# Split the residual combine between the Vector and Pool engines, with per-batch semaphores and the 0.25 factor moved into the expert result copy

A Trainium2 kernel in raw Bass, reviewed for correctness before it was run.

## The reference

~~~python
import numpy as np
import jax
import jax.numpy as jnp
def _softmax(x, axis=-1):
    return jax.nn.softmax(x, axis=axis)
def _gelu(x):
    return jax.nn.gelu(x, approximate=True)
def _silu(x):
    return jax.nn.silu(x)
def _sigmoid(x):
    return jax.nn.sigmoid(x)
def _layernorm(x, axis=-1, eps=1e-05):
    m = jnp.mean(x, axis=axis, keepdims=True)
    v = jnp.var(x, axis=axis, keepdims=True)
    return (x - m) / jnp.sqrt(v + eps)
def _scatter_add(tgt, idx, src, axis=0):
    return tgt.at[idx].add(src)
def _segment_sum(src, seg, n):
    return jax.ops.segment_sum(src, seg, n)
kernel_name = 'mk_macaron_d1_jaxref_r8_92c561'
def setup_inputs(seed: int=0):
    np.random.seed(seed)
    _w = jnp.asarray
    def _L0_attn_setup():
        import jax, jax.numpy as jnp
        import numpy as np
        B, L, D_INNER, N_STATE, DT_RANK = (2, 128, 256, 16, 64)
        key = jax.random.key(seed)
        k0, k1, k2, k3 = jax.random.split(key, 4)
        x = jax.random.normal(k0, (B, L, D_INNER), dtype=jnp.float32)
        W_x = jax.random.normal(k1, (DT_RANK + 2 * N_STATE, D_INNER), dtype=jnp.float32) * 0.02
        W_dt = jax.random.uniform(k2, (D_INNER, DT_RANK), minval=-0.1, maxval=0.1, dtype=jnp.float32)
        inv_dt_min = float(np.log(np.expm1(0.001)))
        inv_dt_max = float(np.log(np.expm1(0.1)))
        b_dt = jax.random.uniform(k3, (D_INNER,), minval=inv_dt_min, maxval=inv_dt_max, dtype=jnp.float32)
        A_log = jnp.log(jnp.broadcast_to(jnp.arange(1, N_STATE + 1, dtype=jnp.float32), (D_INNER, N_STATE)))
        D = jnp.ones((D_INNER,), dtype=jnp.float32)
        return {'x': x, 'W_x': W_x, 'W_dt': W_dt, 'b_dt': b_dt, 'A_log': A_log, 'D': D}
    _L0_attn_in = _L0_attn_setup()
    def _L0_ffn_setup():
        import jax, jax.numpy as jnp
        import numpy as np
        SEQ, BS, D, F, E = (128, 2, 256, 256, 8)
        key = jax.random.key(seed)
        ks = jax.random.split(key, 8)
        s = 0.02
        return {'hidden_states': jax.random.normal(ks[0], (SEQ, BS, D), jnp.float32), 'router_w': jax.random.normal(ks[1], (D, E), jnp.float32) * s, 'gate_w': jax.random.normal(ks[2], (E, D, F), jnp.float32) * s, 'up_w': jax.random.normal(ks[3], (E, D, F), jnp.float32) * s, 'down_w': jax.random.normal(ks[4], (E, F, D), jnp.float32) * s, 'shared_gate_w': jax.random.normal(ks[5], (D, F), jnp.float32) * s, 'shared_up_w': jax.random.normal(ks[6], (D, F), jnp.float32) * s, 'shared_down_w': jax.random.normal(ks[7], (F, D), jnp.float32) * s}
    _L0_ffn_in = _L0_ffn_setup()
    _d = {'L0_attn_x': _L0_attn_in['x'], 'L0_attn_W_x': _L0_attn_in['W_x'], 'L0_attn_W_dt': _L0_attn_in['W_dt'], 'L0_attn_b_dt': _L0_attn_in['b_dt'], 'L0_attn_A_log': _L0_attn_in['A_log'], 'L0_attn_D': _L0_attn_in['D'], 'L0_ffn_router_w': _L0_ffn_in['router_w'], 'L0_ffn_gate_w': _L0_ffn_in['gate_w'], 'L0_ffn_up_w': _L0_ffn_in['up_w'], 'L0_ffn_down_w': _L0_ffn_in['down_w'], 'L0_ffn_shared_gate_w': _L0_ffn_in['shared_gate_w'], 'L0_ffn_shared_up_w': _L0_ffn_in['shared_up_w'], 'L0_ffn_shared_down_w': _L0_ffn_in['shared_down_w']}
    _x0 = _d['L0_attn_x']
    _d['L0_attn_x'] = jax.random.normal(jax.random.fold_in(jax.random.key(seed), 1), (4, 512, 256), dtype=_x0.dtype)
    del _x0
    return _d
def reference(L0_attn_x, L0_attn_W_x, L0_attn_W_dt, L0_attn_b_dt, L0_attn_A_log, L0_attn_D, L0_ffn_router_w, L0_ffn_gate_w, L0_ffn_up_w, L0_ffn_down_w, L0_ffn_shared_gate_w, L0_ffn_shared_up_w, L0_ffn_shared_down_w):
    def _L0_attn_ref(x, W_x, W_dt, b_dt, A_log, D):
        import jax, jax.numpy as jnp
        import numpy as np
        B, L, D_INNER, N_STATE, DT_RANK = (2, 128, 256, 16, 64)
        R = W_dt.shape[1]
        N = A_log.shape[1]
        x_proj = x @ W_x.T
        dt_x, Bm, Cm = jnp.split(x_proj, [R, R + N], axis=-1)
        dt = jax.nn.softplus(dt_x @ W_dt.T + b_dt)
        A = -jnp.exp(A_log)
        dA = jnp.exp(jnp.einsum('bld,dn->bldn', dt, A))
        dBx = jnp.einsum('bld,bln,bld->bldn', dt, Bm, x)
        def step(h, inp):
            dA_t, dBx_t, C_t = inp
            h = dA_t * h + dBx_t
            y_t = jnp.einsum('bdn,bn->bd', h, C_t)
            return (h, y_t)
        h0 = jnp.zeros((x.shape[0], x.shape[2], N), dtype=jnp.float32)
        _, ys = jax.lax.scan(step, h0, (dA.swapaxes(0, 1), dBx.swapaxes(0, 1), Cm.swapaxes(0, 1)))
        y = ys.swapaxes(0, 1) + x * D
        return y
    def _L0_ffn_ref(hidden_states, router_w, gate_w, up_w, down_w, shared_gate_w, shared_up_w, shared_down_w):
        import jax, jax.numpy as jnp
        import numpy as np
        SEQ, BS, D, F, E = (128, 2, 256, 256, 8)
        S, B, Dm = hidden_states.shape
        x = hidden_states.reshape(-1, Dm)
        logits = x @ router_w
        expert_idx = jnp.argmax(logits, axis=-1)
        score = jax.nn.sigmoid(jnp.max(logits, axis=-1))
        xs = x * score[:, None]
        n_experts = router_w.shape[1]
        out = jnp.zeros_like(x)
        for e in range(n_experts):
            m = (expert_idx == e)[:, None]
            xe = jnp.where(m, xs, 0.0)
            h = jax.nn.silu(xe @ gate_w[e]) * (xe @ up_w[e])
            out = out + jnp.where(m, h @ down_w[e], 0.0)
        shared = jax.nn.silu(x @ shared_gate_w) * (x @ shared_up_w) @ shared_down_w
        return (out + shared).reshape(S, B, Dm)
    x = L0_attn_x
    x = x + 0.5 * _L0_ffn_ref(_layernorm(x, axis=-1), L0_ffn_router_w, L0_ffn_gate_w, L0_ffn_up_w, L0_ffn_down_w, L0_ffn_shared_gate_w, L0_ffn_shared_up_w, L0_ffn_shared_down_w)
    x = x + _L0_attn_ref(_layernorm(x, axis=-1), L0_attn_W_x, L0_attn_W_dt, L0_attn_b_dt, L0_attn_A_log, L0_attn_D)
    x = x + 0.5 * _L0_ffn_ref(_layernorm(x, axis=-1), L0_ffn_router_w, L0_ffn_gate_w, L0_ffn_up_w, L0_ffn_down_w, L0_ffn_shared_gate_w, L0_ffn_shared_up_w, L0_ffn_shared_down_w)
    return x
_drawn_inputs = setup_inputs
def setup_inputs(seed=0):
    import zlib
    import numpy as np
    out = dict(_drawn_inputs(seed))
    spreads = {'L0_attn_D': (1.0, 0.2)}
    factors = {'L0_attn_W_x': 4.722,
     'L0_attn_W_dt': 8.0,
     'L0_attn_b_dt': 7.197,
     'L0_attn_A_log': 6.79,
     'L0_ffn_router_w': 8.0,
     'L0_ffn_gate_w': 8.0,
     'L0_ffn_up_w': 8.0,
     'L0_ffn_down_w': 8.0,
     'L0_ffn_shared_gate_w': 4.54,
     'L0_ffn_shared_up_w': 4.483,
     'L0_ffn_shared_down_w': 4.482}
    for name, (base, spread) in spreads.items():
        noise = np.random.default_rng([zlib.crc32(name.encode()), seed]).standard_normal(out[name].shape)
        drawn = base * np.exp(spread * noise) if base else spread * noise
        out[name] = jnp.asarray(drawn.astype(out[name].dtype))
    for name, factor in factors.items():
        out[name] = (out[name] * factor).astype(out[name].dtype)
    return out
~~~

## The kernel before

This version passed the check below.

Parts that the change does not touch are left out, as marked.

~~~python
from contextlib import ExitStack
import concourse.bass as bass
from concourse import mybir
ALU = mybir.AluOpType
ACT = mybir.ActivationFunctionType
AX = mybir.AxisListType
F32 = mybir.dt.float32
BF16 = mybir.dt.bfloat16
I32 = mybir.dt.int32
U32 = mybir.dt.uint32
P = 128
LN_EPS = 1e-5
def macaron_kernel(nc, x, w_xT, w_dtT, b_dt, a_log, d_skip, router_w, gate_w, up_w, down_w,
                   sh_gate_w, sh_up_w, sh_down_w, out):
    BATCH, L, D = x.shape
    E, _, F = gate_w.shape
    R = w_dtT.shape[0]
    N = a_log.shape[1]
    KC = D // P
    LT = L // P
    GT = BATCH * LT
    TOK = GT * P
    RUNS = 2
    NR = GT + E - 1
    TS = NR + 2
    AHEAD = 2
    RING = 4
    SHARED = E
# ... lines 29 to 31 left out
    sorted_rows = [nc.dram_tensor(f"sorted_rows{r}", [NR * P, D + 1], F32, kind="Internal").ap() for r in range(RUNS)]
    sorted_tiles = [rows.rearrange("(j p) d -> p j d", p=P) for rows in sorted_rows]
    token_out = nc.dram_tensor("token_out", [TOK + NR * P, D], F32, kind="Internal").ap()
    token_out_tiles = token_out[0:TOK, :].rearrange("(t p) d -> p t d", p=P)
    with ExitStack() as ctx:
        def sb(name, shape, dt=F32):
            return ctx.enter_context(nc.sbuf_tensor(name, shape, dt))
        def sem(name):
            return ctx.enter_context(nc.semaphore(name))
        x_sb = sb("x_sb", [P, GT, D])
        xn_no = sb("xn_no", [P, GT, D + 1])
        xnT = sb("xnT", [P, KC, TOK])
# ... lines 44 to 60 left out
        zero_row = sb("zero_row", [P, D])
        neg_half = sb("neg_half", [P, LT])
        e_less = sb("e_less", [P, E])
        tile_no = sb("tile_no", [P, NR])
# ... lines 65 to 94 left out
        h_sb = sb("h_sb", [P, 2, F])
        y_sb = sb("y_sb", [P, 4, D])
        da = sb("da", [P, RING, KC, L])
        hs = sb("hs", [P, RING, KC, L])
        dbx = sb("dbx", [P, 2, KC, L])
        gs = sb("gs", [P, 2, KC, L])
        c_sb = sb("c_sb", [P, RING, L])
        xn = xn_no[:, :, 0:D]
        sh_th = hs[:, 0]
        sh_q = hs[:, 1]
        sh_h = gs
        sp_exp = xg[:].rearrange("p a d -> p (a d)").rearrange("p (k t) -> p k t", k=KC)
        sp_ln = y_sb[:].rearrange("p a d -> p (a d)").rearrange("p (k t) -> p k t", k=KC)
        rank_sb = tt[0:R, 0].rearrange("p a t -> p (a t)")
        split_r = tt[:, 1].rearrange("p a t -> p (a t)")
        mid_part = th[:].rearrange("p a f -> p (a f)").bitcast(BF16)[:, 0:L]
        bank = [ctx.enter_context(nc.psum_tensor(f"bank{i}", [P, 512], F32)) for i in range(8)]
        H = bank[0:2]
        T, Y = bank[2], bank[3]
        PB = (bank[4], H[0])
        PC = (bank[5], H[1])
        YA = bank[6:8]
        YS = bank[4:6]
        LG = [b[:, 0:GT * E].rearrange("p (i e) -> p i e", e=E) for b in (YS[0], T)]
        RANK = YS[1][:, 0:E * GT].rearrange("p (e i) -> p e i", e=E)
        COUNT = YS[1][:, E * GT:2 * E * GT].rearrange("p (e i) -> p e i", e=E)
        x_in = [sem(f"x_in{b}") for b in range(BATCH)]
        small_in = sem("small_in")
        a_log_in = sem("a_log_in")
        router_in = sem("router_in")
        shared_in = sem("shared_in")
        experts_in = sem("experts_in")
        zeros_set = sem("zeros_set")
        zeros_out = sem("zeros_out")
        consts = sem("consts")
        pool_chain = sem("pool_chain")
        dve_chain = sem("dve_chain")
        ln_stats, ln_rstd, ln_xn, ln_tp, ln_xnT = (sem(f"ln_{s}") for s in ("stats", "rstd", "xn", "tp", "xnT"))
        rt_logits, rt_top, rt_exp, rt_onehot, rt_count, rt_read, rt_slot, rt_expert, rt_scaled, rt_scattered = (
            sem(f"rt_{s}") for s in ("logits", "top", "exp", "onehot", "count", "read", "slot", "expert", "scaled",
                                     "scattered"))
        sh_gu, sh_tanh, sh_mul, sh_hidden, sh_y, sh_x = (
            sem(f"sh_{s}") for s in ("gu", "tanh", "mul", "hidden", "y", "x"))
        ff_gu, ff_tanh, ff_mul, ff_hidden, ff_tp, ff_tpc, ff_y, ff_yc = (
            sem(f"ff_{s}") for s in ("gu", "tanh", "mul", "hidden", "tp", "tpc", "y", "yc"))
        ff_in = [sem(f"ff_in{u}") for u in range(4)]
        ff_out = [sem(f"ff_out{u}") for u in range(4)]
        ids_set = sem("ids_set")
        ids_in = sem("ids_in")
        back_in = [sem(f"back_in{b}") for b in range(BATCH)]
        back_x = sem("back_x")
        a_ready = sem("a_ready")
        pj_bc, pj_hi, pj_split, pj_rank, pj_rankc, pj_z, pj_abs, pj_exp, pj_w, pj_tmp, pj_corr, pj_ln, pj_max, pj_dt, pj_dtx, pj_xd = (
            sem(f"pj_{s}") for s in ("bc", "hi", "split", "rank", "rankc", "z", "abs", "exp", "w", "tmp", "corr", "ln", "max",
                                     "dt", "dtx", "xd"))
        sc_b, sc_c, sc_cc, sc_da, sc_dbx, sc_h, sc_g, sc_tp, sc_x = (
            sem(f"sc_{s}") for s in ("b", "c", "cc", "da", "dbx", "h", "g", "tp", "x"))
        sc_last = sem("sc_last")
        done = sem("done")
        def pj_banks(b):
            return YA if b == 0 else (T, Y)
        def turn_bank(c, q):
            return Y if c == 2 and q >= 4 else (T, Y)[q % 2]
        def ring(buffer, n0, i2):
            if isinstance(i2, int):
                return buffer[:, (n0 + i2) % RING]
            base = n0 % RING
            return buffer[:, bass.ds(i2 + base if base < 2 else base - i2, 1)].squeeze(1)
        def by_dve(b, n0):
            return b == BATCH - 1 and n0 >= N - 2
        def seq(b):
            return slice((b % 2) * L, (b % 2 + 1) * L)
# ... lines 167 to 170 left out
        def _(sp):
            def rows_of(b):
                return slice(b * LT, (b + 1) * LT)
            for b in range(BATCH):
                sp.dma_start(x_sb[:, rows_of(b), :], x_rows[:, rows_of(b), :]).then_inc(x_in[b], 16)
                if b == 0:
                    sp.dma_start(w_rt[:], router_w.rearrange("(k p) e -> p k e", p=P)).then_inc(router_in, 16)
            sp.dma_start(w_gu[:, :, SHARED, 0:F], sh_gate_w.rearrange("(k p) f -> p k f", p=P)).then_inc(shared_in, 16)
            sp.dma_start(w_gu[:, :, SHARED, F:], sh_up_w.rearrange("(k p) f -> p k f", p=P)).then_inc(shared_in, 16)
            sp.dma_start(w_dn[:, :, SHARED, :], sh_down_w.rearrange("(k p) f -> p k f", p=P)).then_inc(shared_in, 16)
            def fill(r):
                sp.dma_start(sorted_tiles[r][:, :, 0:D], zero_row[:].unsqueeze(1).to_broadcast([P, NR, D])).then_inc(zeros_out, 16)
                sp.dma_start(sorted_tiles[r][:, :, D], pad_no[:].bitcast(F32), allow_slow_non_contiguous=True).then_inc(zeros_out, 16)
            sp.wait_ge(zeros_set, 1)
            sp.wait_ge(ids_set, 1)
            fill(0)
            for k in range(KC):
                for w, lo in ((gate_w, 0), (up_w, F)):
                    sp.dma_start(w_gu[:, k, 0:E, lo:lo + F],
                                 w[:, k * P:(k + 1) * P, :].rearrange("e p f -> p e f")).then_inc(experts_in, 16)
                sp.dma_start(w_dn[:, k, 0:E, :],
                             down_w[:, k * P:(k + 1) * P, :].rearrange("e p f -> p e f")).then_inc(experts_in, 16)
            sp.dma_start(w_x[:, :, 0:R], w_xT[:, 0:R].rearrange("(k p) r -> p k r", p=P)).then_inc(small_in, 16)
            for c in range(3):
                sp.dma_start(w_x[:, :, R + c * 2 * N:R + (c + 1) * 2 * N],
                             w_xT[:, R:].rearrange("(k p) r -> p k r", p=P)).then_inc(small_in, 16)
            sp.dma_start(w_dt[:], w_dtT).then_inc(small_in, 16)
            sp.dma_start(b_sb[:], b_dt).then_inc(small_in, 16)
            sp.dma_start(d_sb[:], d_skip).then_inc(small_in, 16)
            sp.dma_start(a_in[:], a_log.rearrange("(k p) n -> p k n", p=P)).then_inc(a_log_in, 16)
            def load(r, j0, i4=0):
                u = j0 % 4
                if j0 >= 4:
                    sp.wait_ge(ff_tp, TS * r + j0 - 3 + i4)
                elif r > 0:
                    sp.wait_ge(ff_tp, TS * r)
                sp.dma_start(xg[:, u, :], sorted_rows[r][bass.ds((j0 + i4) * P, P), 0:D]).then_inc(ff_in[u], 16)
            for r in range(RUNS):
                sp.wait_ge(rt_scattered, 16 * GT * (r + 1))
                for j in range(4):
                    load(r, j)
                sp.dma_start(row_token[:].bitcast(F32), sorted_tiles[r][:, :, D], allow_slow_non_contiguous=True).then_inc(ids_in, 16)
                for j in range(4, 7):
                    load(r, j)
                with nc.Fori(0, NR - 10, 4, engines=[nc.sync.engine]) as i4:
                    for j0 in range(7, 11):
                        load(r, j0, i4)
                if r == 0:
                    fill(1)
                for u in range(4):
                    sp.wait_ge(ff_out[u], 16 * uses(u) * (r + 1))
                for b in range(BATCH):
                    sp.dma_start(xn[:, rows_of(b), :], token_out_tiles[:, rows_of(b), :]).then_inc(back_in[b], 16)
            for b in range(BATCH):
                sp.wait_ge(back_x, GT + LT * (b + 1))
                sp.dma_start(out_rows[:, rows_of(b), :], x_sb[:, rows_of(b), :]).then_inc(done, 16)
            sp.wait_ge(done, 16 * BATCH)
        @block.gpsimd
        def _(pool):
            chain = [0]
            def link(ins):
                chain[0] += 1
                ins.then_inc(pool_chain, 1)
                pool.wait_ge(pool_chain, chain[0])
            nc.gpsimd.memset(zero_row[:], 0.0).then_inc(zeros_set, 1)
            nc.gpsimd.iota(pad_no[:], [[P, NR]], base=TOK, channel_multiplier=1).then_inc(ids_set, 1)
            nc.gpsimd.iota(xn_no[:, :, D].bitcast(U32), [[P, GT]], base=0, channel_multiplier=1).then_inc(ids_set, 1)
            nc.gpsimd.memset(neg_half[:], -0.5)
            nc.gpsimd.memset(ident[:], 0.0)
            nc.gpsimd.memset(before[:], 1.0)
            nc.gpsimd.memset(ones[:], 1.0)
            nc.gpsimd.memset(ones_e[:], 1.0)
            nc.gpsimd.memset(keep[:], 1.0)
            nc.gpsimd.iota(e_less[:], [[1, E]], base=-E, channel_multiplier=0, allow_small_or_imprecise_dtypes=True)
            nc.gpsimd.iota(tile_no[:], [[1, NR]], base=0, channel_multiplier=0, allow_small_or_imprecise_dtypes=True)
            nc.gpsimd.iota(tile_first[:], [[P, GT]], base=0, channel_multiplier=0, allow_small_or_imprecise_dtypes=True)
            link(nc.gpsimd.memset(pick[:], 0.0))
            nc.gpsimd.affine_select(out=ident[:], in_=ident[:], compare_op=ALU.not_equal, fill=1.0, base=0,
                                    pattern=[[-1, P]], channel_multiplier=1)
            nc.gpsimd.affine_select(out=before[:], in_=before[:], compare_op=ALU.is_gt, fill=0.0, base=0,
                                    pattern=[[1, P]], channel_multiplier=-1)
            nc.gpsimd.memset(keep[:, :, 0:1], 0.0).then_inc(consts, 1)
            for c in range(3):
                pick_step = (nc.gpsimd.affine_select(out=pick[:], in_=pick[:], compare_op=ALU.not_equal, fill=1.0, base=-32 * c,
                                             pattern=[[-1, 2 * N]], channel_multiplier=1))
                if c < 2:
                    link(pick_step)
                else:
                    pick_step.then_inc(consts, 1)
            def rstd_of(c, b):
                tiles = slice(b * LT, (b + 1) * LT)
                pool.wait_ge(ln_stats, BATCH * c + b + 1)
                link(nc.gpsimd.tensor_scalar(var_eps[:, tiles], mv[:, tiles, 1], 1.0, LN_EPS, ALU.mult, ALU.add))
                nc.gpsimd.tensor_tensor(rstd[:, tiles], var_eps[:, tiles], neg_half[:], ALU.pow).then_inc(ln_rstd, 1)
            def project_corr(b, piece):
                corr = dtx[:, :, seq(b)]
                if piece == 0:
                    pool.wait_ge(pj_w, b + 1)
                    nc.gpsimd.tensor_scalar(corr, sp_ln, 1.0, -1.0, ALU.mult, ALU.add).then_inc(pj_tmp, 1)
                elif piece == 1:
                    pool.wait_ge(pj_tmp, b + 1)
                    nc.gpsimd.tensor_tensor(corr, corr, sp_exp, ALU.subtract).then_inc(pj_corr, 1)
                else:
                    pool.wait_ge(pj_max, KC * (b + 1))
                    pool.wait_ge(pj_corr, 2 * b - 1)
                    nc.gpsimd.tensor_tensor(dt_sb[:, :, seq(b)], dt_sb[:, :, seq(b)], corr, ALU.subtract).then_inc(pj_corr, 1)
            def scatter(r):
                pool.wait_ge(rt_slot, r + 1)
                if r == 0:
                    pool.wait_ge(ids_set, 2)
                pool.wait_ge(zeros_out, 32 * (r + 1))
                for i in range(GT):
                    if i % LT == 0:
                        pool.wait_ge(rt_scaled, BATCH * r + i // LT + 1)
                    nc.gpsimd.indirect_dma_start(
                        out=sorted_rows[r], out_offset=bass.IndirectOffsetOnAxis(ap=slot[:, i:i + 1], axis=0),
                        in_=xn_no[:, i, :], in_offset=None).then_inc(rt_scattered, 16)
            def scatter_back(r):
                pool.wait_ge(ids_in, 16 * (r + 1))
                if r > 0:
                    for b in range(BATCH):
                        pool.wait_ge(back_in[b], 16 * r)
                for j in range(NR):
                    pool.wait_ge(ff_yc, 1 + NR * r + j + 1)
                    nc.gpsimd.indirect_dma_start(
                        out=token_out, out_offset=bass.IndirectOffsetOnAxis(ap=row_token[:, j:j + 1], axis=0),
                        in_=y_sb[:, j % 4, :], in_offset=None).then_inc(ff_out[j % 4], 16)
            def scan(b):
                def step(n0, i2=0):
                    s = N * b + n0 + i2
                    pool.wait_ge(sc_h, KC * s + KC)
                    pool.wait_ge(sc_cc, s + 1)
                    if not (b == 0 and n0 < 2):
                        pool.wait_ge(sc_tp, s - 1)
                    nc.gpsimd.tensor_tensor(gs[:, n0 % 2], ring(hs, n0, i2), ring(c_sb, n0, i2).unsqueeze(1).to_broadcast([P, KC, L]),
                                            ALU.mult).then_inc(sc_g, 1)
                step(0)
                step(1)
                step(2)
                if b > 0:
                    rstd_of(2, b - 1)
                step(3)
                with nc.Fori(0, RING - 1, 2, engines=[nc.gpsimd.engine]) as i2:
                    step(4, i2)
                    step(5, i2)
                for piece in range(3):
                    step(8 + piece)
                    if b + 1 < BATCH:
                        project_corr(b + 1, piece)
                step(11)
                for n0 in range(12, N):
                    if not by_dve(b, n0):
                        step(n0)
            for b in range(BATCH):
                rstd_of(0, b)
            scatter(0)
            scatter_back(0)
            for b in range(BATCH):
                rstd_of(1, b)
            for b in range(BATCH):
                scan(b)
            rstd_of(2, BATCH - 1)
            scatter(1)
            scatter_back(1)
        @block.scalar
        def _(act):
            def ln_copy(c, q):
                act.wait_ge(ln_tp, (GT // 2) * c + q + 1)
                src = turn_bank(c, q)[:, :].rearrange("p (i k t) -> p i k t", i=2, k=KC)
                dst = xnT[:, :, 2 * q * P:(2 * q + 2) * P].rearrange("p k (i t) -> p i k t", i=2)
                nc.scalar.activation(dst, src, ACT.Copy).then_inc(ln_xnT, 1)
            def ln_copies(c, b):
                for q in range(2 * b, 2 * b + 2):
                    ln_copy(c, q)
            def shared(r):
                for u in range(2 * BATCH * r, 2 * BATCH * (r + 1)):
                    act.wait_ge(sh_gu, u + 1)
                    if u >= 2:
                        act.wait_ge(sh_mul, u - 1)
                    nc.scalar.activation(sh_th[:, u % 2], (H[0], T)[u % 2][:, :], ACT.Tanh, scale=0.5).then_inc(sh_tanh, 1)
            def routed(r):
                def tanh(j0, i4=0):
                    act.wait_ge(ff_gu, NR * r + j0 + 1 + i4)
                    if r > 0 or j0 >= 2:
                        act.wait_ge(ff_mul, NR * r + j0 - 1 + i4)
                    nc.scalar.activation(th[:, j0 % 2], H[j0 % 2][:, 0:F], ACT.Tanh, scale=0.5).then_inc(ff_tanh, 1)
# ... lines 357 to 480 left out
        def _(pe):
            def ln_transposes(c, b):
                for q in range(2 * b, 2 * b + 2):
# ... lines 484 to 491 left out
                    for i in range(2):
                        for k in range(KC):
                            last = nc.tensor.transpose(dst[:, (i * KC + k) * P:(i * KC + k + 1) * P],
                                                       xn[:, 2 * q + i, k * P:(k + 1) * P], ident[:])
                    last.then_inc(ln_tp, 1)
            def route(r, b):
# ... lines 498 to 512 left out
            def shared_down(r, b):
# ... lines 514 to 516 left out
                for q in range(2 * b, 2 * b + 2):
                    if q >= 2:
                        pe.wait_ge(sh_x, (GT // 2) * r + q - 1)
                    for i in range(2):
                        for k in range(KC):
# ... lines 522 to 541 left out
            def routed(r):
# ... lines 543 to 564 left out
                def down(j0, i4=0):
                    e = pe.value_load(expert[0:1, bass.ds(j0 + i4, 1)], min_val=0, max_val=E - 1)
                    pe.wait_ge(ff_tpc, TS * r + j0 + 3 + i4)
                    pe.wait_ge(ff_yc, 1 + NR * r + j0 + i4)
                    for k in range(KC):
                        last = nc.tensor.matmul(Y[:, 0:D], tt[:, j0 % 2, k], w_dn[:, k, bass.ds(e, 1), :].squeeze(1),
# ... lines 571 to 626 left out
            def scan(b):
                lo = b * L
                def add(n0, i2=0):
                    products = gs
                    if by_dve(b, n0):
# ... lines 632 to 653 left out
                for k in range(KC):
                    for i in range(LT):
                        nc.tensor.matmul(YA[k][:, i * P:(i + 1) * P], xnT[:, k, lo + i * P:lo + (i + 1) * P], ident[:],
                                         start=(i == 0), stop=False, is_transpose=True, skip_group_check=True)
# ... lines 658 to 666 left out
                spread(b, 8)
                add(4)
                if b + 1 < BATCH:
                    project_z(b + 1)
# ... lines 671 to 674 left out
                spread(b, 15)
                add(11)
                if b > 0:
                    ln_transposes(2, b - 1)
                for u in range(4):
                    if b + 1 < BATCH:
                        spread(b + 1, u)
                    add(12 + u)
            pe.wait_ge(consts, 1)
            pe.wait_ge(router_in, 16)
# ... lines 685 to 693 left out
            routed(0)
            pe.wait_ge(ff_yc, 1 + NR)
            pe.wait_ge(small_in, 16 * 7)
            ln_transposes(1, 0)
# ... lines 698 to 717 left out
        def _(dve):
# ... lines 719 to 723 left out
            def stats_of(c, b):
                for i in range(LT * b, LT * (b + 1)):
                    last = nc.vector.bn_stats(stats[:, i], x_sb[:, i, :])
                link(last)
                for i in range(LT * b, LT * (b + 1)):
                    last = nc.vector.bn_aggr(mv[:, i], stats[:, i])
                last.then_inc(ln_stats, 1)
            def normalise(c, b):
                dve.wait_ge(ln_stats, BATCH * c + b + 1)
                dve.wait_ge(ln_rstd, BATCH * c + b + 1)
                for i in range(LT * b, LT * (b + 1)):
                    nc.vector.tensor_scalar(xn[:, i], x_sb[:, i, :], mv[:, i, 0:1], rstd[:, i:i + 1],
                                            ALU.subtract, ALU.mult).then_inc(ln_xn, 1)
            def shared_hidden(r, b, fo):
                u = 2 * BATCH * r + 2 * b + fo
                dve.wait_ge(sh_tanh, u + 1)
                nc.vector.scalar_tensor_tensor(out=sh_q[:, fo], in0=sh_th[:, fo], scalar=1.0, in1=(H[0], T)[fo][:, :],
                                               op0=ALU.add, op1=ALU.mult).then_inc(sh_mul, 1)
                dve.wait_ge(sh_mul, u + 1)
                nc.vector.tensor_tensor(sh_h[:, b % 2, fo], sh_q[:, fo], (H[1], Y)[fo][:, :], ALU.mult).then_inc(sh_hidden, 1)
            def route(r):
                dve.wait_ge(rt_logits, BATCH * (r + 1))
# ... lines 746 to 748 left out
                e_row = e_less[:].unsqueeze(1).to_broadcast([P, GT, E])
                link(nc.vector.tensor_tensor(cand[:], is_top[:], e_row, ALU.mult))
                link(nc.vector.tensor_reduce(first[:], cand[:], AX.X, ALU.min))
                nc.vector.tensor_tensor(onehot[:], e_less[:].unsqueeze(2).to_broadcast([P, E, GT]),
# ... lines 753 to 756 left out
                link(nc.vector.tensor_tensor_scan(upto[:].rearrange(flat), keep[:].rearrange(flat),
                                                  COUNT.rearrange(flat), 0.0, ALU.mult, ALU.add))
                nc.vector.tensor_tensor(slot_m[:, 0], upto[:], COUNT, ALU.subtract)
                link(nc.vector.tensor_tensor(over[:], upto[:, :, GT - 1:GT].to_broadcast([P, E, GT]),
                                             tile_first[:].unsqueeze(1).to_broadcast([P, E, GT]), ALU.is_gt))
                nc.vector.tensor_tensor(slot_m[:, 1], slot_m[:, 0], RANK, ALU.add).then_inc(rt_read, 1)
                link(nc.vector.tensor_reduce(n_tiles[:], over[:], AX.X, ALU.add))
                link(nc.vector.tensor_tensor_scan(tiles_upto[:], ones_e[:], n_tiles[:], 0.0, ALU.mult, ALU.add))
                link(nc.vector.tensor_tensor(start_e[:, 0], tiles_upto[:], n_tiles[:], ALU.subtract))
                link(nc.vector.tensor_scalar(start_e[:, 1], start_e[:, 0], float(P), None, ALU.mult))
                link(nc.vector.tensor_tensor(slot_m[:, 2], slot_m[:, 1], start_e[:, 1].unsqueeze(2).to_broadcast([P, E, GT]), ALU.add))
                link(nc.vector.tensor_tensor(slot_m[:, 3], slot_m[:, 2], onehot[:], ALU.mult))
                link(nc.vector.tensor_reduce(slot_f[:], slot_m[:, 3].rearrange("p e i -> p i e"), AX.X, ALU.add))
                nc.vector.tensor_copy(slot[:], slot_f[:]).then_inc(rt_slot, 1)
                dve.wait_ge(rt_exp, r + 1)
                link(nc.vector.tensor_scalar(score[:, 1], score[:, 0], 1.0, None, ALU.add))
                link(nc.vector.reciprocal(score[:, 2], score[:, 1]))
                link(nc.vector.tensor_tensor(past, tiles_upto[:].unsqueeze(1).to_broadcast([P, NR, E]),
                                             tile_no[:].unsqueeze(2).to_broadcast([P, NR, E]), ALU.is_le))
                link(nc.vector.tensor_reduce(expert_f[:], past, AX.X, ALU.add))
                nc.vector.tensor_scalar(expert[:], expert_f[:], float(E - 1), None, ALU.min).then_inc(rt_expert, 1)
            def scale_rows(r, b):
                dve.wait_ge(ln_tp, (GT // 2) * 2 * r + 2 * b + 2)
                for i in range(LT * b, LT * (b + 1)):
                    last = nc.vector.tensor_scalar(xn[:, i], xn[:, i], score[:, 2, i:i + 1], None, ALU.mult)
                last.then_inc(rt_scaled, 1)
            def shared_result(r, b):
                for q in range(2 * b, 2 * b + 2):
                    dve.wait_ge(sh_y, (GT // 2) * r + q + 1)
                    rows = x_sb[:, 2 * q:2 * q + 2]
                    nc.vector.scalar_tensor_tensor(out=rows, in0=YS[q % 2][:, :].rearrange("p (i d) -> p i d", i=2), scalar=0.25,
                                                   in1=rows, op0=ALU.mult, op1=ALU.add).then_inc(sh_x, 1)
            def shared(r):
                for b in range(BATCH):
                    for fo in range(KC):
                        if b < 2:
                            scale_rows(r, KC * b + fo)
                        if b + fo > 0:
                            shared_hidden(r, b, fo)
                    if b > 0:
                        shared_result(r, b - 1)
                shared_result(r, BATCH - 1)
            def routed(r):
                def hidden(j0, i4=0):
                    u = j0 % 2
                    dve.wait_ge(ff_tanh, NR * r + j0 + 1 + i4)
                    nc.vector.scalar_tensor_tensor(out=q_sb[:, u], in0=th[:, u], scalar=1.0, in1=H[u][:, 0:F],
                                                   op0=ALU.add, op1=ALU.mult).then_inc(ff_mul, 1)
                    dve.wait_ge(ff_mul, NR * r + j0 + 1 + i4)
                    if j0 >= 2:
                        dve.wait_ge(ff_tp, TS * r + j0 + 1 + i4)
                    nc.vector.tensor_tensor(h_sb[:, u], q_sb[:, u], H[u][:, F:], ALU.mult).then_inc(ff_hidden, 1)
                def result(j0, i4=0):
                    u = j0 % 4
                    dve.wait_ge(ff_y, NR * r + j0 + 1 + i4)
                    if r > 0 or j0 >= 4:
                        dve.wait_ge(ff_out[u], 16 * (uses(u) * r + j0 // 4) + 4 * i4)
                    nc.vector.tensor_copy(y_sb[:, u], Y[:, 0:D]).then_inc(ff_yc, 1)
                for j in range(6):
                    hidden(j)
                    if j >= 2:
                        result(j - 2)
                with nc.Fori(0, NR - 10, 4, engines=[nc.vector.engine]) as i4:
                    for j0 in range(6, 10):
                        hidden(j0, i4)
                        result(j0 - 2, i4)
                hidden(NR - 1)
                result(NR - 3)
                result(NR - 2)
                result(NR - 1)
            def combine(r, b):
                if b == 0:
                    dve.wait_ge(sh_x, (GT // 2) * (r + 1))
                dve.wait_ge(back_in[b], 16 * (r + 1))
                for i in range(LT * b, LT * (b + 1)):
                    nc.vector.scalar_tensor_tensor(out=x_sb[:, i], in0=xn[:, i], scalar=0.25, in1=x_sb[:, i],
                                                   op0=ALU.mult, op1=ALU.add).then_inc(back_x, 1)
            def project_split(b):
                ts = slice(b * L, (b + 1) * L)
                dve.wait_ge(pj_hi, b + 1)
                link(nc.vector.tensor_tensor(split_r[0:96], pj_banks(b)[0][0:96, :], bc_parts[:, ts], ALU.subtract))
                nc.vector.tensor_copy(bc_parts[32:64, ts], split_r[32:64])
                link(nc.vector.tensor_copy(mid_part[64:96], split_r[64:96]))
                nc.vector.tensor_tensor(bc_parts[64:96, ts], split_r[64:96], mid_part[64:96], ALU.subtract).then_inc(pj_split, 1)
            def project_w(b):
                dve.wait_ge(pj_exp, KC * (b + 1))
                nc.vector.tensor_scalar(sp_ln, sp_exp, 1.0, None, ALU.add).then_inc(pj_w, 1)
            def project_tmp(b):
                dve.wait_ge(pj_w, b + 1)
                nc.vector.scalar_tensor_tensor(out=sp_exp, in0=sp_ln, scalar=-1.0, in1=sp_exp, op0=ALU.add, op1=ALU.subtract).then_inc(pj_tmp, 1)
                dve.wait_ge(pj_max, KC * (b + 1))
                dve.wait_ge(pj_tmp, b + 1)
                link(nc.vector.tensor_tensor(dt_sb[:, :, seq(b)], dt_sb[:, :, seq(b)], sp_exp, ALU.subtract))
            def project_dt(b):
                dve.wait_ge(pj_ln, KC * (b + 1))
                if b > 0:
                    dve.wait_ge(pj_corr, 2 * b)
                nc.vector.tensor_tensor(dt_sb[:, :, seq(b)], dt_sb[:, :, seq(b)], sp_ln, ALU.add).then_inc(pj_dt, 1)
                dve.wait_ge(pj_dt, b + 1)
                nc.vector.tensor_tensor(dtx[:, :, seq(b)], dt_sb[:, :, seq(b)], xnT[:, :, b * L:(b + 1) * L], ALU.mult).then_inc(pj_dtx, 1)
            def product(b, n0, i2=0):
                s = N * b + n0 + i2
# ... lines 859 to 863 left out
                nc.vector.tensor_tensor(dbx[:, n0 % 2], dtx[:, :, seq(b)],
                                        PB[n0 % 2][:, :].unsqueeze(1).to_broadcast([P, KC, L]), ALU.mult).then_inc(sc_dbx, 1)
            def scan(b):
                def states(n0, i2=0):
                    s = N * b + n0 + i2
                    for k in range(KC):
# ... lines 870 to 872 left out
                        dve.wait_ge(sc_da, KC * s + k + 1)
                        nc.vector.tensor_tensor_scan(ring(hs, n0, i2)[:, k], ring(da, n0, i2)[:, k], dbx[:, n0 % 2, k], 0.0, ALU.mult, ALU.add).then_inc(sc_h, 1)
                        if k == 0:
                            if n0 < N - 1:
# ... lines 877 to 901 left out
            def last_products():
                b = BATCH - 1
                for n0 in range(N - 2, N):
                    dve.wait_ge(sc_h, KC * (N * b + n0 + 1))
                    dve.wait_ge(sc_cc, N * b + n0 + 1)
                    nc.vector.tensor_tensor(dbx[:, n0 % 2], hs[:, n0 % RING], c_sb[:, n0 % RING].unsqueeze(1).to_broadcast([P, KC, L]),
                                            ALU.mult).then_inc(sc_last, 1)
            def add_y(b):
                dve.wait_ge(sc_tp, N * (b + 1))
                for k in range(KC):
                    rows = x_sb[:, b * LT:(b + 1) * LT, k * P:(k + 1) * P]
                    nc.vector.tensor_tensor(rows, rows, YA[k][:, :].rearrange("p (i d) -> p i d", i=LT), ALU.add).then_inc(sc_x, 1)
            nc.vector.memset(first[:], 0.0).then_inc(ff_yc, 1)
            dve.wait_ge(consts, 1)
            for b in range(BATCH):
                dve.wait_ge(x_in[b], 16)
                stats_of(0, b)
                if b > 0:
                    normalise(0, b - 1)
            normalise(0, BATCH - 1)
            route(0)
            shared(0)
            routed(0)
            dve.wait_ge(small_in, 16 * 7)
            for b in range(BATCH):
                combine(0, b)
                dve.wait_ge(back_x, LT * (b + 1))
                stats_of(1, b)
                if b > 0:
                    normalise(1, b - 1)
                if b == 2:
                    project_split(0)
                if b == 3:
                    project_w(0)
                    project_tmp(0)
            normalise(1, BATCH - 1)
            project_dt(0)
            product(0, 0)
            for b in range(BATCH):
                scan(b)
            last_products()
            add_y(BATCH - 1)
            dve.wait_ge(sc_x, KC * BATCH)
            stats_of(2, BATCH - 1)
            normalise(2, BATCH - 1)
            route(1)
            shared(1)
            routed(1)
            for b in range(BATCH):
                combine(1, b)
_NAMES = ['x', 'W_x', 'W_dt', 'b_dt', 'A_log', 'D', 'router_w', 'gate_w', 'up_w', 'down_w',
          'shared_gate_w', 'shared_up_w', 'shared_down_w']
def kernel(**inputs):
    import numpy as np
    import concourse.bacc as bacc
    from concourse.bass_utils import run_bass_kernel_spmd
    nc = bacc.Bacc("TRN2", target_bir_lowering=False, num_devices=1)
    arrays, args = {}, []
    for name in _NAMES:
        full = next(k for k in inputs if k in ("L0_attn_" + name, "L0_ffn_" + name))
        a = np.asarray(inputs[full])
        if name in ("W_x", "W_dt"):
            a = a.T
        if name in ("b_dt", "D"):
            a = a.reshape(-1, P).T
        a = np.ascontiguousarray(a)
        arrays["in_" + name] = a
        args.append(nc.dram_tensor("in_" + name, a.shape, mybir.dt.from_np(a.dtype), kind="ExternalInput").ap())
    shape = np.asarray(inputs["L0_attn_x"]).shape
    out = nc.dram_tensor("out", shape, F32, kind="ExternalOutput").ap()
# ... lines 972 to 975 left out
~~~

## The change

The residual add after each routed FFN pass takes Vector time, so part of it goes to the Pool engine: batches 2 and 3 in the first run and batch 2 in the second. The factor 0.25 is applied when the expert result leaves PSUM, which turns the combine into a plain add that one `tensor_tensor` per batch can do on either engine. `back_x` becomes one semaphore per batch, so that each consumer waits for exactly the rows it needs whichever engine produced them.

~~~diff
--- before.py
+++ after.py
@@ -141,9 +141,9 @@
         ff_out = [sem(f"ff_out{u}") for u in range(4)]
         ids_set = sem("ids_set")
         ids_in = sem("ids_in")
         back_in = [sem(f"back_in{b}") for b in range(BATCH)]
-        back_x = sem("back_x")
+        back_x = [sem(f"back_x{b}") for b in range(BATCH)]
         a_ready = sem("a_ready")
         pj_bc, pj_hi, pj_split, pj_rank, pj_rankc, pj_z, pj_abs, pj_exp, pj_w, pj_tmp, pj_corr, pj_ln, pj_max, pj_dt, pj_dtx, pj_xd = (
             sem(f"pj_{s}") for s in ("bc", "hi", "split", "rank", "rankc", "z", "abs", "exp", "w", "tmp", "corr", "ln", "max",
                                      "dt", "dtx", "xd"))
@@ -221,9 +221,9 @@
                     sp.wait_ge(ff_out[u], 16 * uses(u) * (r + 1))
                 for b in range(BATCH):
                     sp.dma_start(xn[:, rows_of(b), :], token_out_tiles[:, rows_of(b), :]).then_inc(back_in[b], 16)
             for b in range(BATCH):
-                sp.wait_ge(back_x, GT + LT * (b + 1))
+                sp.wait_ge(back_x[b], RUNS)
                 sp.dma_start(out_rows[:, rows_of(b), :], x_sb[:, rows_of(b), :]).then_inc(done, 16)
             sp.wait_ge(done, 16 * BATCH)
         @block.gpsimd
         def _(pool):
@@ -294,8 +294,13 @@
                     pool.wait_ge(ff_yc, 1 + NR * r + j + 1)
                     nc.gpsimd.indirect_dma_start(
                         out=token_out, out_offset=bass.IndirectOffsetOnAxis(ap=row_token[:, j:j + 1], axis=0),
                         in_=y_sb[:, j % 4, :], in_offset=None).then_inc(ff_out[j % 4], 16)
+            def combine(r, b):
+                pool.wait_ge(sh_x, (GT // 2) * (r + 1))
+                pool.wait_ge(back_in[b], 16 * (r + 1))
+                rows = x_sb[:, LT * b:LT * (b + 1)]
+                nc.gpsimd.tensor_tensor(rows, rows, xn[:, LT * b:LT * (b + 1)], ALU.add).then_inc(back_x[b], 1)
             def scan(b):
                 def step(n0, i2=0):
                     s = N * b + n0 + i2
                     pool.wait_ge(sc_h, KC * s + KC)
@@ -324,15 +329,20 @@
             for b in range(BATCH):
                 rstd_of(0, b)
             scatter(0)
             scatter_back(0)
-            for b in range(BATCH):
-                rstd_of(1, b)
+            combine(0, 2)
+            rstd_of(1, 0)
+            rstd_of(1, 1)
+            combine(0, 3)
+            rstd_of(1, 2)
+            rstd_of(1, 3)
             for b in range(BATCH):
                 scan(b)
             rstd_of(2, BATCH - 1)
             scatter(1)
             scatter_back(1)
+            combine(1, 2)
         @block.scalar
         def _(act):
             def ln_copy(c, q):
                 act.wait_ge(ln_tp, (GT // 2) * c + q + 1)
@@ -810,9 +820,9 @@
                     u = j0 % 4
                     dve.wait_ge(ff_y, NR * r + j0 + 1 + i4)
                     if r > 0 or j0 >= 4:
                         dve.wait_ge(ff_out[u], 16 * (uses(u) * r + j0 // 4) + 4 * i4)
-                    nc.vector.tensor_copy(y_sb[:, u], Y[:, 0:D]).then_inc(ff_yc, 1)
+                    nc.vector.tensor_scalar(y_sb[:, u], Y[:, 0:D], 0.25, None, ALU.mult).then_inc(ff_yc, 1)
                 for j in range(6):
                     hidden(j)
                     if j >= 2:
                         result(j - 2)
@@ -827,11 +837,10 @@
             def combine(r, b):
                 if b == 0:
                     dve.wait_ge(sh_x, (GT // 2) * (r + 1))
                 dve.wait_ge(back_in[b], 16 * (r + 1))
-                for i in range(LT * b, LT * (b + 1)):
-                    nc.vector.scalar_tensor_tensor(out=x_sb[:, i], in0=xn[:, i], scalar=0.25, in1=x_sb[:, i],
-                                                   op0=ALU.mult, op1=ALU.add).then_inc(back_x, 1)
+                rows = x_sb[:, LT * b:LT * (b + 1)]
+                nc.vector.tensor_tensor(rows, rows, xn[:, LT * b:LT * (b + 1)], ALU.add).then_inc(back_x[b], 1)
             def project_split(b):
                 ts = slice(b * L, (b + 1) * L)
                 dve.wait_ge(pj_hi, b + 1)
                 link(nc.vector.tensor_tensor(split_r[0:96], pj_banks(b)[0][0:96, :], bc_parts[:, ts], ALU.subtract))
@@ -923,10 +932,11 @@
             shared(0)
             routed(0)
             dve.wait_ge(small_in, 16 * 7)
             for b in range(BATCH):
-                combine(0, b)
-                dve.wait_ge(back_x, LT * (b + 1))
+                if b < 2:
+                    combine(0, b)
+                dve.wait_ge(back_x[b], 1)
                 stats_of(1, b)
                 if b > 0:
                     normalise(1, b - 1)
                 if b == 2:
@@ -946,9 +956,9 @@
             normalise(2, BATCH - 1)
             route(1)
             shared(1)
             routed(1)
-            for b in range(BATCH):
+            for b in (0, 1, 3):
                 combine(1, b)
 _NAMES = ['x', 'W_x', 'W_dt', 'b_dt', 'A_log', 'D', 'router_w', 'gate_w', 'up_w', 'down_w',
           'shared_gate_w', 'shared_up_w', 'shared_down_w']
 def kernel(**inputs):
~~~

## The check

The check is the build for the chip, then a run in the instruction-level simulator with its race detector on. The run must end, and the outputs must be finite and agree with the reference within bounds. The ways it can end:

A. it passes
B. a data race: two accesses to the same memory (SBUF, PSUM or DRAM) that nothing orders, a PSUM bank conflict among them
C. a semaphore race: a wait that different increments can meet, or an increment or clear that is not ordered with a wait and can change what the wait sees
D. deadlock or hang: instructions wait on each other for ever, whether the build finds the cycle, the simulator stops, or the run times out
E. NaN or inf turns up in an output or on the way
F. wrong values: finite, but they differ from the reference by more than the check allows
G. a read of memory that was never written or still holds another tile's data, or an access out of bounds
H. the build refuses the kernel: no space, an operand or instruction that the hardware rules do not allow, or a check of the builder such as low-precision accumulation
I. the chip stops the program with an error

## The review, before the run

Sizes: BATCH = 4, L = 512, D = 256, so LT = 4, GT = 16, KC = 2, NR = 23 and RUNS = 2.

**`back_x` counts.** Each combine now increments once.
- `back_x[0]` and `back_x[1]` get one increment per run from Vector, total 2.
- `back_x[2]` gets (0,2) and (1,2), both from Pool, total 2.
- `back_x[3]` gets (0,3) from Pool and (1,3) from Vector, total 2.

SP's `sp.wait_ge(back_x[b], RUNS)` is met in every case and needs both increments. The mixed semaphore `back_x[3]` is the one to doubt. Vector passes `dve.wait_ge(back_x[3], 1)` long before it issues its own combine(1,3). Only Pool's increment can meet that wait, and the two increments are ordered.

**Deadlock between Pool and Vector.** Pool's order is combine(0,2), rstd 0, rstd 1, combine(0,3), rstd 2, rstd 3.
- Vector at b=1 needs `ln_rstd` ≥ 5. Pool reaches rstd_of(1,0) after combine(0,2), which needs only `sh_x` ≥ 8 and `back_in[2]` ≥ 16.
- SP issues all four `back_in` loads together after the `ff_out` waits, so they depend on no rstd.
- Vector at b=2 waits for `back_x[2]`, already given, then for `ln_rstd` ≥ 6.
- Vector at b=3 waits for `back_x[3]`. Pool gives it after rstd_of(1,1), which needs `ln_stats` ≥ 6, and Vector produced that at b=1.
- rstd 2 and rstd 3 need `ln_stats` 7 and 8, produced after those waits. No cycle appears.
- In run 1, combine(1,2) follows `scatter_back(1)`. It waits for `sh_x` ≥ 16 and `back_in[2]` ≥ 32, and neither depends on a later Pool step.

**`x_sb`, rows of batches 2 and 3.** The last Vector writer before Pool is `shared_result`, two `sh_x` increments per batch, 8 per run. Pool waits for `(GT // 2) * (r + 1)`, so every such write and the earlier stats reads are behind it. Vector reads the rows in `stats_of(1, b)` only after `dve.wait_ge(back_x[b], 1)`. The later `add_y` follows on Vector. In run 1 the only later reader is SP's output DMA, behind `back_x[2]` ≥ 2. Concurrent Vector and Pool combines touch disjoint rows.

**`xn`.** SP's DMA writes it; Pool reads it after `back_in[b]`; `normalise(1, b)` overwrites it. In the first run Vector no longer waits on `back_in[2]` or `back_in[3]` itself, but Pool does before the add that raises `back_x`, so the order is transitive. The run-1 DMA into the same rows comes after `rt_scattered` = 512, far behind the Pool reads. The index column `xn_no[:, :, D]` is outside the 256-wide slice.

**Vector against itself.** Combine(0,0) and combine(1,0) still wait for `sh_x`; the tuple `(0, 1, 3)` begins with 0, so that guard survives. The read of `x_sb` after the add is guarded by `back_x[b]`.

**`y_sb`.** The `tensor_scalar` keeps the same source, destination and `ff_yc` increment, so the Y bank and the `ff_out` reuse waits are unchanged. The `sp_ln` alias is written at b=3, after Vector saw `back_in[0]`. SP issued that load only after all `ff_out` DMAs had landed.

**Numerics.** Multiplying by 0.25 is exact in the normal fp32 range, and one add then rounds as before. The scale is applied once: both combines dropped it, and `shared_result` keeps its own 0.25.

**Build rules.** The Pool add has only SBUF operands, in line with the Trainium skill's PSUM page, which bars GpSimd from PSUM. All operands are [128, 4, 256] fp32. The `tensor_scalar` form with `None` as second scalar is used elsewhere in the file. Three more semaphores bring the total to roughly 90, below the 256 on the core, of which some are reserved. Every visible use of `back_x` is indexed.

The least trusted place is `back_x[3]`, with two producing engines, together with the transitive `xn` ordering. Both close on the waits quoted.

Chances: A 0.92, B 0.025, C 0.02, D 0.015, E 0.002, F 0.008, G 0.003, H 0.006, I 0.001.

Forecast: A

## The result

The version passed the check.

## Which parts matter

Each of these was run through the same check:

- the change without its part at lines 335 to 814 (from `@block.scalar`) of the kernel before: deadlocked ("DeadlockException: Deadlock detected! / simulate(): machine quiescent with 5 timeline(s) still parked — deadlock: /   core 0 I-237: parked on SemWait { wait: SyncWait { sync_type: semaphore, id: 159, ant_name: Some("back_x2"), wait_mode: sem_ge_imm, wait_value: Some(2), wait_reg: None }, receive_overhead_ns: 0 }")

## Why

The check passed. One run with a part left out settles the semaphore count for batch 2. The other points rest on the printed lines.

**Counts on `back_x`.** Each combine now issues one instruction and one increment, and SP waits with `sp.wait_ge(back_x[b], RUNS)`, where RUNS is 2.
- Vector gives both increments for batches 0 and 1.
- Pool gives both for batch 2.
- Batch 3 gets its first from Pool and its second from Vector.

**The run with a part left out.** By the diff's line numbers, the part at lines 335 to 814 holds two edits: Pool's final `combine(1, 2)` and the `tensor_scalar` in `result`. Without it the run deadlocked, and the printed timeline was parked on `back_x2` with `wait_value: Some(2)`.

The waiter is SP's output loop at b = 2, after the output DMAs of batches 0 and 1. Pool's program then ends with `scatter_back(1)`. Vector's last loop is `for b in (0, 1, 3):`. Pool's `combine(0, 2)` had given one increment, and no instruction was left to give the second. This is a missing increment rather than a cycle. The message counts five parked timelines; the waits of the other four are not printed.

**Pool's order in the first run.** Pool executes `combine(0, 2)`, rstd 0, rstd 1, `combine(0, 3)`, rstd 2, rstd 3.
- Vector waits for `back_x[2]` at b = 2, before it produces the seventh `ln_stats`, which `rstd_of(1, 2)` needs. Pool's `combine(0, 2)` comes earlier than that.
- Vector waits for `back_x[3]` at b = 3, before the eighth `ln_stats`, which `rstd_of(1, 3)` needs. Pool's `combine(0, 3)` comes earlier than that.
- Before it, the highest `ln_stats` count that Pool needs is 6, which Vector gives at b = 1.

Had `combine(0, 3)` followed `rstd_of(1, 3)`, Pool would have held at `ln_stats` 8, while Vector, earlier in its own code than that increment, held at `back_x[3]`: a cycle (not run).

**`x_sb` across engines.** `shared_result` raises `sh_x` twice per batch, 8 per run, and Pool waits for `(GT // 2) * (r + 1)`, which is 8 and then 16. Vector's earlier writes are therefore finished. Vector reads the combined rows only after `dve.wait_ge(back_x[b], 1)`. Without Pool's own `sh_x` wait, the order visible in the printed lines would rest on Vector's program order, which puts `shared_result` before the `result` steps that raise `ff_yc`, and on Pool's own waits for `ff_yc` in `scatter_back` (not run).

**`xn`.** In the first run Vector no longer waits on `back_in[2]` or `back_in[3]`. The chain is the DMA, then `back_in[b]`, then Pool's add, then `back_x[b]`, then Vector's `normalise(1, b)`. That wait on `back_x` covers both the DMA's write and Pool's read.

**Numerics.** Multiplying by 0.25 is exact in the normal fp32 range, so scaling in `result` and adding later rounds once, as the fused form did. Both combines dropped the factor. Keeping it there as well, or dropping it from `result`, would make the expert term wrong by a factor of four (not run).

**Not settled.** The part that was left out also removed the new scaling, but that run stopped in the deadlock, so it says nothing on values. No part was tested for Pool's order, for the `sh_x` wait or for the `xn` chain. Nothing shown measures whether the split is faster.

## On a chip

The simulator pass leaves the gain open: by the Trainium skill's SBUF page, a Vector instruction with two SBUF inputs and a GpSimd instruction that reads SBUF contend for the shared read interface, and the later one fully blocks. The Vector and Pool adds are both of this kind, so they may serialise where they overlap. No chip run or timing is shown.

## The review in hindsight

The forecast of A was right. The deciding step was the table of `back_x` increments per batch, ending in "is met in every case and needs both increments". The run with a part left out confirmed its second half: with one increment missing on `back_x2`, SP stayed parked at a wait for 2.

The deadlock section was also sound. It followed Pool's new order against `ln_stats`, `ln_rstd` and `back_x` with numbers, and placed each combine ahead of the rstd that depends on it. It closed the `xn` ordering through `back_x` rather than assuming it.

The review named `back_x[3]`, with its two producing engines, as least trusted together with the `xn` ordering, and gave the reason why only Pool's increment can meet the wait for 1. The one part that was tested touched `back_x[2]` and the scaling instead, so that choice was not tested on its own. No real flaw stands out.

## What to carry to other kernels

When work moves from one engine to another, list for each semaphore which instruction on which engine gives every increment, and compare the total with every wait, including the final output wait. A work item taken out of one engine's loop must appear in the other's program: here, leaving out one Pool call parked the output wait for ever. In an engine with an in-order program, also check that the moved item comes before any wait that needs its result indirectly.
